# A change to a kernel

A Trainium2 kernel in raw Bass. Each change is traced through the code before it is run; then its result is given, and at the end why.

## The inputs

From the reference program:

~~~python
kernel_name = 'mk_dlrm_tower_d1_rec_r8_7601f8'
~~~

The reference program's inputs, by name, type and shape:

~~~text
dense_ctx: float32 [1024, 16]
ids: int32 [1024, 39]
tbl_0: float32 [12500, 16]
tbl_1: float32 [12500, 16]
tbl_2: float32 [125000, 16]
tbl_3: float32 [125000, 16]
tbl_4: float32 [125000, 16]
tbl_5: float32 [1000, 16]
tbl_6: float32 [1250, 16]
tbl_7: float32 [12500, 16]
tbl_8: float32 [1000, 16]
tbl_9: float32 [125000, 16]
tbl_10: float32 [1250, 16]
tbl_11: float32 [12500, 16]
tbl_12: float32 [1250, 16]
tbl_13: float32 [12500, 16]
tbl_14: float32 [125000, 16]
tbl_15: float32 [12500, 16]
tbl_16: float32 [125000, 16]
tbl_17: float32 [1000, 16]
tbl_18: float32 [125000, 16]
tbl_19: float32 [1250, 16]
tbl_20: float32 [125000, 16]
tbl_21: float32 [1000, 16]
tbl_22: float32 [12500, 16]
tbl_23: float32 [125000, 16]
tbl_24: float32 [12500, 16]
tbl_25: float32 [1000, 16]
tbl_26: float32 [12500, 16]
tbl_27: float32 [1000, 16]
tbl_28: float32 [1250, 16]
tbl_29: float32 [12500, 16]
tbl_30: float32 [12500, 16]
tbl_31: float32 [1000, 16]
tbl_32: float32 [1250, 16]
tbl_33: float32 [1250, 16]
tbl_34: float32 [125000, 16]
tbl_35: float32 [1250, 16]
tbl_36: float32 [125000, 16]
tbl_37: float32 [1250, 16]
tbl_38: float32 [125000, 16]
W_top1: float32 [208, 512]
b_top1: float32 [512]
W_top2: float32 [512, 256]
b_top2: float32 [256]
W_top3: float32 [256, 1]
L0_rec_W0: float32 [1521, 128]
L0_rec_W1: float32 [2496, 128]
~~~

## The kernel

This version passes the check below. Parts that the changes do not touch are left out, as marked.

~~~python
from contextlib import ExitStack
import numpy as np
import concourse.bass as bass
from concourse import mybir
FIELDS, DIM, BATCH = 39, 16, 1024
HALF, WIDE = 64, 128
DENSE, TOP1, TOP2 = 16, 512, 256
P = 128
U = 512
S = U // DIM
UNITS = BATCH // S
RU = 4
ROUNDS = UNITS // RU
RS = RU * S
FB, FG = P // S, 10
EB = 6
CYC = 3
PAIR0 = FIELDS * CYC
NEAR, FAR = 4, 3
TILES0 = NEAR + FAR
HOP = 20
ROWS = FIELDS + HOP + CYC - 1
STORED = FB * FG
WRAPS = [(STORED, 0, 1, S, P), (STORED + FB - 1, 1, 5, 0, P), (STORED + 5 * FB - 1, 5, 6, 0, (ROWS - STORED - 5 * FB + 1) * S)]
GI, SI = 8, 5
GJ, TJ = 16, 4
DVE_LO = (2, 2, 2, 3)
POOL_LO = (2, 2, 1, 0)
SPLIT = tuple(a + b for a, b in zip(DVE_LO, POOL_LO))
PLAIN = tuple(SI - n for n in SPLIT)
REST = tuple(SI - n for n in DVE_LO)
DMAX, LMAX, SMAX, RMAX = max(DVE_LO), max(POOL_LO), max(SPLIT), max(REST)
NSPLIT, NPLAIN = sum(SPLIT), sum(PLAIN)
S_AT = [sum(SPLIT[:t]) for t in range(TJ)]
P_AT = [sum(PLAIN[:t]) for t in range(TJ)]
POOLED = [t for t in range(TJ) if POOL_LO[t]]
NPOOLED = len(POOLED)
ZR_BUFS, HI_BUFS, LO_BUFS, PLO_BUFS = 3, 3, 2, 2
FIRST_UNITS, POOL_GATHERS = 3, (2, 3, 3, 4)
LATE_NEAR = {1: 1, 2: 0, 3: 0}
DIRECT_DENSE = HALF + DENSE
M1, M2 = TOP1 // P, TOP2 // P
GROUPS = M1 + M2 + 1
FACTORS = [("own", 0, 0), ("hop", 0, 0), ("hid", 0, 0), ("own", 1, 0), ("hid", 0, 1), ("hop", 1, 0),
           ("hid", 0, 2), ("hid", 0, 3), ("own", 2, 0), ("hop", 2, 0)]
for _u in range(1, UNITS):
    _hid = [("hid", _u, t) for t in range(TJ)]
    if _u + 2 < UNITS:
        _n = LATE_NEAR.get(_u, -1) + 1
        FACTORS += _hid[:_n] + [("own", _u + 2, 0)] + _hid[_n:_n + 1] + [("hop", _u + 2, 0)] + _hid[_n + 1:]
    else:
        FACTORS += _hid
FACTOR_AT = {f: k for k, f in enumerate(FACTORS)}
MOVED = [f for f in FACTORS if f[:2] not in (("own", 0), ("hop", 0), ("hid", 0))]
MOVED_AT = {f: k for k, f in enumerate(MOVED)}
def tower(nc, table, ids, id_base, w0_ij, w0_ji, sel_pair, sel_hid, w1_split, w1_plain, dense_t, w_top1, b_top1, w_top2, b_top2,
          w_top3, out):
    f32, f32r, i32 = mybir.dt.float32, mybir.dt.float32r, mybir.dt.int32
    ALU, ACT, AX = mybir.AluOpType, mybir.ActivationFunctionType, mybir.AxisListType
    x_dram = nc.dram_tensor("x_dram", (UNITS, ROWS, U), f32, kind="Internal").ap()
    h_dram = nc.dram_tensor("h_dram", (UNITS, HALF, U), f32, kind="Internal").ap()
    X_UNIT, H_UNIT = ROWS * U, HALF * U
    with ExitStack() as ctx:
        def sb(name, shape, dtype=f32):
            return ctx.enter_context(nc.sbuf_tensor(name, shape, dtype))
        def ps(name, shape):
            return ctx.enter_context(nc.psum_tensor(name, shape, f32))
        def sem(name):
            return ctx.enter_context(nc.semaphore(name))
        w0_sb = sb("w0_sb", [PAIR0, TILES0, WIDE])
# ... lines 71 to 73 left out
        wt1_sb = sb("wt1_sb", [P, 2, TOP1])
        wt2_sb = sb("wt2_sb", [P, M1, TOP2])
        wt3_sb = sb("wt3_sb", [P, M2])
        bt1_sb = sb("bt1_sb", [P, M1])
        bt2_sb = sb("bt2_sb", [P, M2])
# ... lines 79 to 81 left out
        own = sb("own", [PAIR0, U])
        hop = sb("hop", [PAIR0, U])
        near = sb("near", [PAIR0, NEAR, U])
        feat_rep = [sb(f"feat_rep{k}", [P, SI, U]) for k in range(2)]
        hid_rep = [sb(f"hid_rep{k}", [P, TJ, U]) for k in range(2)]
# ... lines 87 to 94 left out
        top0 = low[0:DIRECT_DENSE, :]
        y_sb = low[96:97, :]
        top1 = sb("top1", [P, BATCH])
        h1 = sb("h1", [P, M1, RS])
        h2 = sb("h2", [P, M2, RS])
        pair_pick = hid_rep[0][0:FIELDS, :, :].rearrange("p t u -> p (t u)")[:, 0:(NEAR + 2) * PAIR0].rearrange("p (n l) -> p n l", l=PAIR0)
        hid_pick = hid_rep[0][HALF:P, 2, :].rearrange("p (t l) -> p t l", l=P)
        x_first = hid_rep[0][0:FIELDS, 3, :]
        own_first = hid_rep[1][0:PAIR0, 0, :]
        hop_first = hid_rep[1][0:PAIR0, 1, :]
        w0_back = z0[:, :, 0:WIDE]
        w1_whole = feat_rep[1][:].rearrange("p s u -> p (s u)")[:, 0:NSPLIT * WIDE].rearrange("p (n l) -> p n l", l=WIDE)
        cur0 = ps("cur0", [P, U])
        factor = [ps(f"factor{k}", [P, U]) for k in range(2)]
        wide = ps("wide", [P, DMAX + 1, U])
        zs = wide[:, 0:DMAX, :]
        cur1 = wide[:, DMAX, :]
        mlp_ps = ps("mlp_ps", [P, M1, RS])
        ids_in = sem("ids_in")
        rows_made = sem("rows_made")
        w0_in = sem("w0_in")
        picks_in = sem("picks_in")
        x_first_in = sem("x_first_in")
        pair_spread = sem("pair_spread")
        hid_spread = sem("hid_spread")
        first_moved = sem("first_moved")
        w1_in = sem("w1_in")
        mlp_in = sem("mlp_in")
        w0_folded = sem("w0_folded")
        w1_rounded = sem("w1_rounded")
        w1_parted = sem("w1_parted")
        gathered = [sem(f"gathered{q}") for q in range(EB)]
# ... lines 127 to 133 left out
        z0_made = sem("z0_made")
        zs_made = sem("zs_made")
        zr_made = sem("zr_made")
# ... lines 137 to 148 left out
        sum0_done = sem("sum0_done")
        sum1_done = sem("sum1_done")
        mlp_mm = sem("mlp_mm")
        mlp_act = sem("mlp_act")
        y_stored = sem("y_stored")
        def stored(u):
            return 16 * (1 + len(WRAPS)) * (u // EB + 1) - (16 * len(WRAPS) if u % EB == 0 else 0)
        def h_at(u):
            return 16 * ((u + 1) // 2)
        def near_made(u):
            return 2 * u + 2
        def far_made(u):
            return 2 * u + 3
        def pooled(u, t):
            return NPOOLED * u + POOLED.index(t)
# ... lines 164 to 167 left out
        def _(pool):
            def gather(k):
                u, g = divmod(k, FG)
                q = u % EB
                if u >= EB and g == 0:
                    pool.wait_ge(x_stored[q], stored(u - EB))
                nc.gpsimd.indirect_dma_start(
                    emb[q][:, g, :], None, table,
                    bass.IndirectOffsetOnAxis(ids_sb[:, k:k + 1], 0)).then_inc(gathered[q], 16)
            def make_plo(u, t):
                n, k = TJ * u + t, pooled(u, t)
                pool.wait_ge(phi_made, k + 1)
                if k >= PLO_BUFS:
                    pool.wait_ge(plo_used, k - PLO_BUFS + 1)
                nc.gpsimd.tensor_tensor(z_plo[k % PLO_BUFS][:, 0:POOL_LO[t], :], zr[n % ZR_BUFS][:, 0:POOL_LO[t], :],
                                        z_hi[n % HI_BUFS][:, DVE_LO[t]:SPLIT[t], :].bitcast(f32), ALU.subtract).then_inc(plo_made, 1)
            pool.wait_ge(rows_made, 1)
            for k in range(FIRST_UNITS * FG):
                gather(k)
            k = FIRST_UNITS * FG
            for u in range(UNITS):
                for t in range(TJ):
                    if t in POOLED:
                        make_plo(u, t)
                    for _ in range(POOL_GATHERS[t]):
                        if k < min(u + EB, UNITS) * FG:
                            gather(k)
                            k += 1
        @block.sync
        def _(sp):
            sp.dma_start(ids_sb[:], ids).then_inc(ids_in, 16)
            sp.dma_start(base_sb[:], id_base).then_inc(ids_in, 16)
            sp.dma_start(w0_sb[:], w0_ij).then_inc(w0_in, 16)
            sp.dma_start(w0_back, w0_ji).then_inc(w0_in, 16)
            sp.dma_start(pair_pick, sel_pair).then_inc(picks_in, 16)
            sp.dma_start(hid_pick, sel_hid).then_inc(picks_in, 16)
            sp.dma_start(w1_whole, w1_split).then_inc(w1_in, 16)
            sp.dma_start(w1_sb[:], w1_plain).then_inc(w1_in, 16)
            def store_x(u):
                q = u % EB
                sp.wait_ge(gathered[q], 16 * FG * (u // EB + 1))
                sp.dma_start(bass.AP(x_dram.tensor, u * X_UNIT, [[DIM, P], [FB * U, FG], [1, DIM]]),
                             emb[q][:, :, :]).then_inc(x_stored[q], 16)
                for row, g0, g1, p0, p1 in WRAPS if u else []:
                    sp.dma_start(bass.AP(x_dram.tensor, u * X_UNIT + row * U, [[DIM, p1 - p0], [FB * U, g1 - g0], [1, DIM]]),
                                 emb[q][p0:p1, g0:g1, :]).then_inc(x_stored[q], 16)
            def load_first():
                sp.wait_ge(x_stored[0], stored(0))
                sp.dma_start(x_first, bass.AP(x_dram.tensor, 0, [[U, FIELDS], [1, U]])).then_inc(x_first_in, 16)
            def load_pair(u):
                sp.wait_ge(x_stored[u % EB], stored(u))
                if u > 1:
                    sp.wait_ge(factor_moved, MOVED_AT["hop", u - 1, 0] + 1)
                sp.dma_start(own[:], bass.AP(x_dram.tensor, u * X_UNIT, [
                    [U, FIELDS], [0, CYC], [1, U]])).then_inc(own_in, 16)
                if u > 1:
                    sp.wait_ge(z0_made, far_made(u - 1))
                sp.dma_start(near[:], bass.AP(x_dram.tensor, u * X_UNIT, [
                    [U, FIELDS], [NEAR * U, CYC], [1, NEAR * U]])).then_inc(near_in, 16)
                sp.dma_start(hop[:], bass.AP(x_dram.tensor, u * X_UNIT + HOP * U, [
                    [U, FIELDS], [U, CYC], [1, U]])).then_inc(hop_in, 16)
            def load_feat(u):
                if u == 1:
                    sp.wait_ge(w1_parted, 1)
                if u >= 2:
                    sp.wait_ge(zr_made, TJ * (u - 1))
                sp.dma_start(feat_rep[u % 2][:], bass.AP(x_dram.tensor, u * X_UNIT, [
                    [0, GJ], [SI * U, GI], [1, SI * U]])).then_inc(feat_in[u % 2], 16)
            def store_hidden(u):
                sp.wait_ge(act0_done, u + 1)
                sp.dma_start(bass.AP(h_dram.tensor, u * H_UNIT, [[U, HALF], [1, U]]),
                             act0[u % 2][HALF:, :]).then_inc(h_stored[u % 2], 16)
            def load_hidden(u):
                if u == 1:
                    sp.wait_ge(z0_made, far_made(0))
                elif u == 2:
                    sp.wait_ge(pair_spread, NEAR + 2)
                    sp.wait_ge(hid_spread, TJ)
                elif u > 2:
                    sp.wait_ge(factor_moved, MOVED_AT["hid", u - 2, TJ - 1] + 1)
                sp.wait_ge(h_stored[u % 2], h_at(u))
                sp.dma_start(hid_rep[u % 2][:], bass.AP(h_dram.tensor, u * H_UNIT, [
                    [TJ * U, GJ], [0, GI], [1, TJ * U]])).then_inc(hid_in[u % 2], 16)
            def load_tower():
                sp.dma_start(wt1_sb[0:HALF, 0, :], w_top1[0:HALF, :]).then_inc(mlp_in, 16)
                sp.dma_start(wt1_sb[:, 1, :], w_top1[HALF:HALF + P, :]).then_inc(mlp_in, 16)
                sp.dma_start(wt1_sb[HALF:DIRECT_DENSE, 0, :], w_top1[HALF + P:, :]).then_inc(mlp_in, 16)
                sp.dma_start(wt2_sb[:], w_top2.rearrange("(k p) m -> p k m", p=P)).then_inc(mlp_in, 16)
                sp.dma_start(wt3_sb[:], w_top3).then_inc(mlp_in, 16)
                sp.dma_start(bt1_sb[:], b_top1).then_inc(mlp_in, 16)
                sp.dma_start(bt2_sb[:], b_top2).then_inc(mlp_in, 16)
                sp.dma_start(top0[HALF:DIRECT_DENSE, :], dense_t).then_inc(mlp_in, 16)
            store_x(0)
            load_first()
            load_feat(0)
            store_x(1)
            load_pair(1)
            store_x(2)
            load_feat(1)
            load_pair(2)
            load_hidden(1)
            for u in range(UNITS):
                if u > max(LATE_NEAR) and u + 3 < UNITS:
                    store_x(u + 3)
                if 0 < u < UNITS - 1:
                    load_feat(u + 1)
                    load_hidden(u + 1)
                if u <= max(LATE_NEAR):
                    store_x(u + 3)
                if u + 3 < UNITS:
                    load_pair(u + 3)
                if u + 2 < UNITS:
                    store_hidden(u + 2)
                if u == 3:
                    load_tower()
            sp.wait_ge(mlp_act, GROUPS * ROUNDS)
            sp.dma_start(out.rearrange("b o -> o b"), y_sb[:]).then_inc(y_stored, 16)
            sp.wait_ge(y_stored, 16)
        @block.scalar
        def _(act):
            act.wait_ge(w1_in, 32)
            nc.scalar.activation(w1_hi[:], w1_whole, ACT.Copy).then_inc(w1_rounded, 1)
            def relu0(u):
                act.wait_ge(cur0_done, u + 1)
                if u == 2:
                    act.wait_ge(hid_spread, TJ)
                elif u > 2:
                    act.wait_ge(h_stored[u % 2], h_at(u - 2))
                if u >= 2:
                    act.wait_ge(sum0_done, u - 1)
                nc.scalar.activation(act0[u % 2][:], cur0[:], ACT.Relu).then_inc(act0_done, 1)
            def relu1(u):
                act.wait_ge(lo_used, TJ * (u + 1))
                if u >= 2:
                    act.wait_ge(sum1_done, u - 1)
                nc.scalar.activation(act1[u % 2][:], cur1, ACT.Relu).then_inc(act1_done, 1)
            def round_hi(u, t):
                n = TJ * u + t
                act.wait_ge(zs_made, n + 1)
                if n >= HI_BUFS:
                    act.wait_ge(hi_used, n - HI_BUFS + 1)
                    act.wait_ge(plo_made, pooled_to(n - HI_BUFS))
                nc.scalar.activation(z_hi[n % HI_BUFS][:, 0:DVE_LO[t], :], zs[:, 0:DVE_LO[t], :], ACT.Copy).then_inc(hi_made, 1)
            def round_phi(u, t):
                n = TJ * u + t
                act.wait_ge(zr_made, n + 1)
                nc.scalar.activation(z_hi[n % HI_BUFS][:, DVE_LO[t]:SPLIT[t], :], zr[n % ZR_BUFS][:, 0:POOL_LO[t], :], ACT.Copy).then_inc(phi_made, 1)
# ... lines 315 to 332 left out
            def move(*f):
                move_factor(FACTOR_AT[f])
            def mlp1(r):
                act.wait_ge(mlp_mm, 3 * r + 1)
                for m in range(M1):
                    nc.scalar.activation(h1[:, m, :], mlp_ps[:, m, :], ACT.Relu, bias=bt1_sb[:, m:m + 1]).then_inc(mlp_act, 1)
            def mlp2(r):
                act.wait_ge(mlp_mm, 3 * r + 2)
                for m in range(M2):
                    nc.scalar.activation(h2[:, m, :], mlp_ps[:, m, :], ACT.Relu, bias=bt2_sb[:, m:m + 1]).then_inc(mlp_act, 1)
            def mlp3(r):
                act.wait_ge(mlp_mm, 3 * r + 3)
                nc.scalar.activation(y_sb[:, r * RS:(r + 1) * RS], mlp_ps[0:1, M2, :], ACT.Copy).then_inc(mlp_act, 1)
            def store_hidden(u):
                act.wait_ge(act0_done, u + 1)
                act.dma_start(bass.AP(h_dram.tensor, u * H_UNIT, [[U, HALF], [1, U]]),
                              act0[u % 2][HALF:, :]).then_inc(h_stored[u % 2], 16)
            def tower_step(u):
                r, q = u // RU - 1, u % RU
                if r >= 0 and q == 1:
                    act.wait_ge(mlp_in, 16 * 8)
                    mlp1(r)
                elif r >= 0 and q == 2:
                    mlp2(r)
                elif r >= 0 and q == 3:
                    mlp3(r)
            def unit_first():
                act.wait_ge(pair_spread, 1)
                nc.scalar.activation(own_first, factor[0][0:PAIR0, :], ACT.Copy).then_inc(first_moved, 1)
                act.wait_ge(pair_spread, 2)
                nc.scalar.activation(hop_first, factor[1][0:PAIR0, :], ACT.Copy).then_inc(first_moved, 1)
                relu0(0)
                move("own", 1, 0)
                round_hi(0, 0)
                round_phi(0, 0)
                move("hop", 1, 0)
                round_hi(0, 1)
                round_phi(0, 1)
                round_hi(0, 2)
                relu0(1)
                store_hidden(1)
                round_phi(0, 2)
                move("own", 2, 0)
                round_hi(0, 3)
                move("hop", 2, 0)
                relu0(2)
                move("hid", 1, 0)
            def unit_late(u):
                if LATE_NEAR[u] == 1:
                    move("hid", u, 1)
                    round_hi(u, 0)
                    relu1(u - 1)
                    round_phi(u, 0)
                    move("own", u + 2, 0)
                    round_hi(u, 1)
                    move("hid", u, 2)
                    round_phi(u, 1)
                    move("hop", u + 2, 0)
                    round_hi(u, 2)
                    move("hid", u, 3)
                    round_phi(u, 2)
                    round_hi(u, 3)
                else:
                    round_hi(u, 0)
                    relu1(u - 1)
                    move("own", u + 2, 0)
                    round_phi(u, 0)
                    move("hid", u, 1)
                    move("hop", u + 2, 0)
                    round_hi(u, 1)
                    move("hid", u, 2)
                    round_phi(u, 1)
                    move("hid", u, 3)
                    round_hi(u, 2)
                    round_phi(u, 2)
                    round_hi(u, 3)
                relu0(u + 2)
                if u + 1 not in LATE_NEAR:
                    move("own", u + 3, 0)
                move("hid", u + 1, 0)
            def unit(u):
                round_hi(u, 0)
                relu1(u - 1)
                if u < UNITS - 2:
                    move("hop", u + 2, 0)
                round_phi(u, 0)
                move("hid", u, 1)
                round_hi(u, 1)
                move("hid", u, 2)
                round_phi(u, 1)
                move("hid", u, 3)
                if u < UNITS - 2:
                    relu0(u + 2)
                tower_step(u)
                round_hi(u, 2)
                round_phi(u, 2)
                round_hi(u, 3)
                if u + 3 < UNITS:
                    move("own", u + 3, 0)
                if u + 1 < UNITS:
                    move("hid", u + 1, 0)
# ... lines 434 to 437 left out
                else:
                    unit(u)
            relu1(UNITS - 1)
            mlp1(ROUNDS - 1)
            mlp2(ROUNDS - 1)
            mlp3(ROUNDS - 1)
        @block.vector
        def _(dve):
            dve.wait_ge(ids_in, 32)
            nc.vector.tensor_tensor(ids_sb[:].rearrange("p (u g) -> p u g", g=FG), ids_sb[:].rearrange("p (u g) -> p u g", g=FG),
                                    base_sb[:].unsqueeze(1).broadcast_to([P, UNITS, FG]), ALU.add).then_inc(rows_made, 1)
            dve.wait_ge(w0_in, 32)
            nc.vector.tensor_tensor(w0_sb[:], w0_sb[:], w0_back, ALU.add).then_inc(w0_folded, 1)
            dve.wait_ge(w1_rounded, 1)
            nc.vector.tensor_tensor(w1_lo[:], w1_whole, w1_hi[:].bitcast(f32), ALU.subtract).then_inc(w1_parted, 1)
            def times(out, left, right, n):
                return nc.vector.tensor_tensor(out, left, right.unsqueeze(1).broadcast_to([right.shape[0], n, U]), ALU.mult)
            def make_z0_first():
                dve.wait_ge(w0_folded, 1)
                dve.wait_ge(first_moved, 1)
                dve.wait_ge(pair_spread, 4)
                times(z0[:, 0:2, :], wide[0:PAIR0, 0:2, :], own_first, 2).then_inc(z0_made, 1)
                dve.wait_ge(pair_spread, 6)
                times(z0[:, 2:NEAR, :], wide[0:PAIR0, 2:NEAR, :], own_first, NEAR - 2).then_inc(z0_made, 1)
                dve.wait_ge(first_moved, 2)
                times(z0[:, NEAR:, :], wide[0:PAIR0, 0:FAR, :], hop_first, FAR).then_inc(z0_made, 1)
            def make_z0_near(u):
                dve.wait_ge(near_in, 16 * u)
                dve.wait_ge(factor_moved, MOVED_AT["own", u, 0] + 1)
                dve.wait_ge(cur0_done, u)
                times(z0[:, 0:NEAR, :], near[:], factor[FACTOR_AT["own", u, 0] % 2][0:PAIR0, :], NEAR).then_inc(z0_made, 1)
            def make_z0_far(u):
                dve.wait_ge(factor_moved, MOVED_AT["hop", u, 0] + 1)
                times(z0[:, NEAR:, :], near[:, 0:FAR, :], factor[FACTOR_AT["hop", u, 0] % 2][0:PAIR0, :], FAR).then_inc(z0_made, 1)
            def make_products(u, t):
                n, k = TJ * u + t, FACTOR_AT["hid", u, t]
                if u:
                    dve.wait_ge(factor_moved, MOVED_AT["hid", u, t] + 1)
                else:
                    dve.wait_ge(hid_spread, t + 1)
                if n:
                    dve.wait_ge(lo_made, n)
                else:
                    dve.wait_ge(z0_made, far_made(0))
                times(zs[:, 0:DVE_LO[t], :], feat_rep[u % 2][:, 0:DVE_LO[t], :], factor[k % 2][:], DVE_LO[t]).then_inc(zs_made, 1)
                if n >= ZR_BUFS:
                    dve.wait_ge(zr_used, n - ZR_BUFS + 1)
                    dve.wait_ge(plo_made, pooled_to(n - ZR_BUFS))
                times(zr[n % ZR_BUFS][:, 0:REST[t], :], feat_rep[u % 2][:, DVE_LO[t]:, :], factor[k % 2][:], REST[t]).then_inc(zr_made, 1)
            def make_lo(u, t):
                n = TJ * u + t
                dve.wait_ge(hi_made, n + 1)
                if n >= LO_BUFS:
                    dve.wait_ge(lo_used, n - LO_BUFS + 1)
                nc.vector.tensor_tensor(z_lo[n % LO_BUFS][:, 0:DVE_LO[t], :], zs[:, 0:DVE_LO[t], :],
                                        z_hi[n % HI_BUFS][:, 0:DVE_LO[t], :].bitcast(f32), ALU.subtract).then_inc(lo_made, 1)
            def sum0(u):
                dve.wait_ge(act0_done, u + 1)
                nc.vector.tensor_reduce(top0[0:HALF, u * S:(u + 1) * S], act0[u % 2][0:HALF, :].rearrange("p (s d) -> p s d", d=DIM), AX.X, ALU.add).then_inc(sum0_done, 1)
            def sum1(u):
                dve.wait_ge(act1_done, u + 1)
                nc.vector.tensor_reduce(top1[:, u * S:(u + 1) * S], act1[u % 2][:].rearrange("p (s d) -> p s d", d=DIM), AX.X, ALU.add).then_inc(sum1_done, 1)
            def unit_first():
                make_z0_first()
                sum0(0)
                dve.wait_ge(feat_in[0], 16)
                make_products(0, 0)
                make_lo(0, 0)
                make_z0_near(1)
                make_products(0, 1)
                make_lo(0, 1)
                make_z0_far(1)
                make_products(0, 2)
                make_lo(0, 2)
                make_products(0, 3)
                make_z0_near(2)
                make_lo(0, 3)
                make_z0_far(2)
                sum0(1)
            def unit_late(u):
                dve.wait_ge(feat_in[u % 2], 16 * (u // 2 + 1))
                for t in range(TJ):
                    make_products(u, t)
                    make_lo(u, t)
                    if t == LATE_NEAR[u]:
                        make_z0_near(u + 2)
                    elif t == LATE_NEAR[u] + 1:
                        make_z0_far(u + 2)
                        sum1(u - 1)
                    if t == 0 and u < 3:
                        sum0(u + 1)
                if LATE_NEAR[u] == 0:
                    sum0(u + 2)
            def unit(u):
                ahead = u < UNITS - 2
                if ahead:
                    make_z0_near(u + 2)
                dve.wait_ge(feat_in[u % 2], 16 * (u // 2 + 1))
                make_products(u, 0)
                make_lo(u, 0)
                if ahead:
                    make_z0_far(u + 2)
                make_products(u, 1)
                make_lo(u, 1)
                sum1(u - 1)
                make_products(u, 2)
                make_lo(u, 2)
                make_products(u, 3)
                if ahead:
                    sum0(u + 2)
                make_lo(u, 3)
# ... lines 549 to 554 left out
            sum1(UNITS - 1)
        @block.tensor
        def _(pe):
            def spread_pair():
                pe.wait_ge(picks_in, 32)
                pe.wait_ge(x_first_in, 16)
                for k in range(2):
                    nc.tensor.matmul(factor[k][0:PAIR0, :], pair_pick[:, NEAR + k, :], x_first, start=True, stop=True).then_inc(pair_spread, 1)
                for t in range(NEAR):
                    nc.tensor.matmul(wide[0:PAIR0, t, :], pair_pick[:, t, :], x_first, start=True, stop=True).then_inc(pair_spread, 1)
            def spread_hid(t):
                if t == 0:
                    pe.wait_ge(act0_done, 1)
                elif t == TJ - 1:
                    pe.wait_ge(z0_made, far_made(1))
                else:
                    pe.wait_ge(zr_made, t)
                nc.tensor.matmul(factor[FACTOR_AT["hid", 0, t] % 2][:], hid_pick[:, t, :], act0[0][HALF:, :], start=True, stop=True).then_inc(hid_spread, 1)
            def layer0(u):
                if u:
                    pe.wait_ge(act0_done, u)
                    pe.wait_ge(z0_made, near_made(u))
                for t in range(NEAR):
                    if u == 0 and t % 2 == 0:
                        pe.wait_ge(z0_made, t // 2 + 1)
                    nc.tensor.matmul(cur0[:], w0_sb[:, t, :], z0[:, t, :], start=t == 0, stop=False)
                pe.wait_ge(z0_made, far_made(u))
                for t in range(NEAR, TILES0):
                    last = nc.tensor.matmul(cur0[:], w0_sb[:, t, :], z0[:, t, :], start=False, stop=t == TILES0 - 1)
                last.then_inc(cur0_done, 1)
            def pool_lo(u, t):
                n, k = TJ * u + t, pooled(u, t)
                pe.wait_ge(plo_made, k + 1)
                for s in range(POOL_LO[t]):
                    last = nc.tensor.matmul(cur1, w1_hi[:, S_AT[t] + DVE_LO[t] + s, :], z_plo[k % PLO_BUFS][:, s, :], start=False, stop=False)
                last.then_inc(plo_used, 1)
            def layer1(u):
                for t in range(TJ):
                    n = TJ * u + t
                    if u == 0 and t < 2:
                        spread_hid(t + 1)
                    pe.wait_ge(zr_made, n + 1)
                    if t == 0 and u:
                        pe.wait_ge(act1_done, u)
                    for s in range(PLAIN[t]):
                        last = nc.tensor.matmul(cur1, w1_sb[:, P_AT[t] + s, :], zr[n % ZR_BUFS][:, POOL_LO[t] + s, :],
                                                start=t == 0 and s == 0, stop=False)
                    last.then_inc(zr_used, 1)
                    pe.wait_ge(hi_made, n + 1)
                    for s in range(SPLIT[t]):
                        if s == DVE_LO[t]:
                            pe.wait_ge(phi_made, pooled(u, t) + 1)
                        nc.tensor.matmul(cur1, w1_hi[:, S_AT[t] + s, :], z_hi[n % HI_BUFS][:, s, :], start=False, stop=False)
                        last = nc.tensor.matmul(cur1, w1_lo[:, S_AT[t] + s, :], z_hi[n % HI_BUFS][:, s, :], start=False, stop=False)
                    last.then_inc(hi_used, 1)
                    if t - 1 in POOLED:
                        pool_lo(u, t - 1)
                    pe.wait_ge(lo_made, n + 1)
                    for s in range(DVE_LO[t]):
                        last = nc.tensor.matmul(cur1, w1_hi[:, S_AT[t] + s, :], z_lo[n % LO_BUFS][:, s, :], start=False,
                                                stop=t == TJ - 1 and s == DVE_LO[t] - 1)
                    last.then_inc(lo_used, 1)
                    if u == 0 and t == 1:
                        layer0(1)
                        spread_hid(3)
                    elif u == 0 and t == 3:
                        layer0(2)
                    elif u in LATE_NEAR and t == LATE_NEAR[u] + 1:
                        layer0(u + 2)
            def mlp1(r):
                pe.wait_ge(mlp_in, 16 * 8)
                pe.wait_ge(sum0_done, RU * r + RU)
                pe.wait_ge(sum1_done, RU * r + RU)
                if r:
                    pe.wait_ge(mlp_act, GROUPS * r)
                for m in range(M1):
                    for part, src in enumerate((top0, top1)):
                        last = nc.tensor.matmul(mlp_ps[:, m, :], wt1_sb[0:src.shape[0], part, m * P:(m + 1) * P],
                                                src[:, r * RS:(r + 1) * RS], start=part == 0, stop=part == 1)
                last.then_inc(mlp_mm, 1)
            def mlp2(r):
                pe.wait_ge(mlp_act, GROUPS * r + M1)
                for m in range(M2):
                    for k in range(M1):
                        last = nc.tensor.matmul(mlp_ps[:, m, :], wt2_sb[:, k, m * P:(m + 1) * P], h1[:, k, :],
                                                start=k == 0, stop=k == M1 - 1)
                last.then_inc(mlp_mm, 1)
            def mlp3(r):
                pe.wait_ge(mlp_act, GROUPS * r + M1 + M2)
                for k in range(M2):
                    last = nc.tensor.matmul(mlp_ps[0:1, M2, :], wt3_sb[:, k:k + 1], h2[:, k, :],
                                            start=k == 0, stop=k == M2 - 1)
                last.then_inc(mlp_mm, 1)
            pe.wait_ge(w0_folded, 1)
            pe.wait_ge(gathered[0], 16 * FG)
            for _ in range(6):
                nc.tensor.matmul(mlp_ps[:].rearrange("p m n -> p (m n)"), w0_sb[:, 0, :], w0_sb[:, 0:U // WIDE, :], start=True, stop=True)
            spread_pair()
            layer0(0)
            spread_hid(0)
            pe.wait_ge(w1_parted, 1)
            for u in range(UNITS):
                r, q = u // RU - 1, u % RU
                if r >= 0 and q == 1:
# ... lines 659 to 663 left out
                if max(LATE_NEAR) < u < UNITS - 2:
                    layer0(u + 2)
                layer1(u)
            mlp1(ROUNDS - 1)
            mlp2(ROUNDS - 1)
            mlp3(ROUNDS - 1)
def pair_rows():
    ij = np.full((FIELDS, CYC, TILES0), -1)
    ji = ij.copy()
    def pair(i, c, t, a, b, far):
        if far <= FIELDS // 2:
            ij[i, c, t] = a * FIELDS + b
            if far:
                ji[i, c, t] = b * FIELDS + a
    for i in range(FIELDS):
        for c in range(CYC):
            for t in range(NEAR):
                pair(i, c, t, i, (i + NEAR * c + t) % FIELDS, NEAR * c + t)
            for t in range(FAR):
                pair(i, c, NEAR + t, (i + HOP + c) % FIELDS, (i + NEAR * c + t) % FIELDS, HOP + c - NEAR * c - t)
    return ij.reshape(PAIR0, TILES0), ji.reshape(PAIR0, TILES0)
def picks():
    row = np.arange(PAIR0)
    i, c = row // CYC, row % CYC
    pair = np.zeros((FIELDS, NEAR + 2, PAIR0), np.float32)
    for t in range(NEAR):
        pair[(i + NEAR * c + t) % FIELDS, t, row] = 1
    pair[i, NEAR, row] = 1
    pair[(i + HOP + c) % FIELDS, NEAR + 1, row] = 1
    p = np.arange(P)
    hid = np.zeros((HALF, TJ, P), np.float32)
    for t in range(TJ):
        hid[p // GI * TJ + t, t, p] = 1
    return pair, hid
def kernel(**inputs):
    import concourse.bacc as bacc
    from concourse.bass_utils import run_bass_kernel_spmd
    a = {k: np.asarray(v) for k, v in inputs.items()}
    tables = [a[f"tbl_{f}"] for f in range(FIELDS)]
    begin = np.cumsum([0] + [t.shape[0] for t in tables])[:FIELDS].astype(np.int32)
    fields = np.append(np.arange(FIELDS), 0)
    ids = a["ids"][:, fields].reshape(UNITS, S, FG, FB).transpose(3, 1, 0, 2).reshape(P, UNITS * FG)
    id_base = np.repeat(begin[fields].reshape(FG, FB).T, S, axis=0)
    w0 = a["L0_rec_W0"]
    w0 = np.concatenate([np.concatenate([w0[:, HALF:], w0[:, :HALF]], 1), np.zeros((1, WIDE), w0.dtype)])
    ij, ji = pair_rows()
    sel_pair, sel_hid = picks()
    w1 = a["L0_rec_W1"].reshape(FIELDS, HALF, WIDE)
    w1 = np.concatenate([w1, np.zeros((GI * SI - FIELDS, HALF, WIDE), w1.dtype)])
    w1 = w1.reshape(GI, SI, GJ, TJ, WIDE).transpose(2, 0, 3, 1, 4).reshape(P, TJ, SI, WIDE)
    w1_split = np.concatenate([w1[:, t, :SPLIT[t]] for t in range(TJ)], 1)
    w1_plain = np.concatenate([w1[:, t, SPLIT[t]:] for t in range(TJ)], 1)
    arrays = {
        "table": np.concatenate(tables), "ids": ids, "id_base": id_base,
        "w0_ij": w0[ij], "w0_ji": w0[ji], "sel_pair": sel_pair, "sel_hid": sel_hid, "w1_split": w1_split, "w1_plain": w1_plain, "dense_t": a["dense_ctx"].T,
        "w_top1": a["W_top1"], "w_top2": a["W_top2"],
        "b_top1": a["b_top1"].reshape(-1, P).T, "b_top2": a["b_top2"].reshape(-1, P).T,
        "w_top3": a["W_top3"].reshape(-1, P).T,
    }
    arrays = {k: np.ascontiguousarray(v) for k, v in arrays.items()}
    nc = bacc.Bacc("TRN2", target_bir_lowering=False, num_devices=1)
    aps = {k: nc.dram_tensor(k, v.shape, mybir.dt.from_np(v.dtype), kind="ExternalInput").ap() for k, v in arrays.items()}
    out = nc.dram_tensor("out", (BATCH, 1), mybir.dt.float32, kind="ExternalOutput").ap()
    tower(nc, out=out, **aps)
    r = run_bass_kernel_spmd(nc, [arrays], core_ids=[0])
    return r.results[0]["out"]
~~~

## The check

Each version is built for the chip and then run in the instruction-level simulator with its race detector on. The run must end, and the outputs must be finite and agree with the reference within bounds. A version can fail by a data race, a semaphore race, a deadlock, NaN or inf, wrong values, a read of memory that it has not written, or a refusal by the build. The simulator fills memory that was never written with NaN and refuses most reads of bytes that still belong to an earlier tile.

## Change 1, to the kernel above

~~~diff
--- before.py
+++ after.py
@@ -36,13 +36,12 @@
 POOLED = [t for t in range(TJ) if POOL_LO[t]]
 NPOOLED = len(POOLED)
 ZR_BUFS, HI_BUFS, LO_BUFS, PLO_BUFS = 3, 3, 2, 2
-FIRST_UNITS, POOL_GATHERS = 3, (2, 3, 3, 4)
+FIRST_GATHERS, UNIT0_GATHERS, POOL_GATHERS = 32, (3, 5, 3, 4), (2, 3, 3, 4)
 LATE_NEAR = {1: 1, 2: 0, 3: 0}
 DIRECT_DENSE = HALF + DENSE
 M1, M2 = TOP1 // P, TOP2 // P
 GROUPS = M1 + M2 + 1
-FACTORS = [("own", 0, 0), ("hop", 0, 0), ("hid", 0, 0), ("own", 1, 0), ("hid", 0, 1), ("hop", 1, 0),
-           ("hid", 0, 2), ("hid", 0, 3), ("own", 2, 0), ("hop", 2, 0)]
+FACTORS = [("hid", 0, 0), ("hid", 0, 1), ("own", 1, 0), ("hop", 1, 0), ("hid", 0, 2), ("hid", 0, 3), ("own", 2, 0), ("hop", 2, 0)]
 for _u in range(1, UNITS):
     _hid = [("hid", _u, t) for t in range(TJ)]
     if _u + 2 < UNITS:
@@ -51,9 +50,9 @@
     else:
         FACTORS += _hid
 FACTOR_AT = {f: k for k, f in enumerate(FACTORS)}
-MOVED = [f for f in FACTORS if f[:2] not in (("own", 0), ("hop", 0), ("hid", 0))]
+MOVED = [f for f in FACTORS if f[:2] != ("hid", 0)]
 MOVED_AT = {f: k for k, f in enumerate(MOVED)}
-def tower(nc, table, ids, id_base, w0_ij, w0_ji, sel_pair, sel_hid, w1_split, w1_plain, dense_t, w_top1, b_top1, w_top2, b_top2,
+def tower(nc, table, ids, id_base, w0_ij, w0_ji, sel_near, sel_hid, w1_split, w1_plain, dense_t, w_top1, b_top1, w_top2, b_top2,
           w_top3, out):
     f32, f32r, i32 = mybir.dt.float32, mybir.dt.float32r, mybir.dt.int32
     ALU, ACT, AX = mybir.AluOpType, mybir.ActivationFunctionType, mybir.AxisListType
@@ -97,11 +96,10 @@
         top1 = sb("top1", [P, BATCH])
         h1 = sb("h1", [P, M1, RS])
         h2 = sb("h2", [P, M2, RS])
-        pair_pick = hid_rep[0][0:FIELDS, :, :].rearrange("p t u -> p (t u)")[:, 0:(NEAR + 2) * PAIR0].rearrange("p (n l) -> p n l", l=PAIR0)
+        near_pick = hid_rep[0][0:PAIR0, 0, 0:NEAR * PAIR0].rearrange("p (n l) -> p n l", l=PAIR0)
         hid_pick = hid_rep[0][HALF:P, 2, :].rearrange("p (t l) -> p t l", l=P)
-        x_first = hid_rep[0][0:FIELDS, 3, :]
-        own_first = hid_rep[1][0:PAIR0, 0, :]
-        hop_first = hid_rep[1][0:PAIR0, 1, :]
+        hop_first = hid_rep[0][0:PAIR0, 1, :]
+        own_first = hid_rep[0][0:PAIR0, 3, :]
         w0_back = z0[:, :, 0:WIDE]
         w1_whole = feat_rep[1][:].rearrange("p s u -> p (s u)")[:, 0:NSPLIT * WIDE].rearrange("p (n l) -> p n l", l=WIDE)
         cur0 = ps("cur0", [P, U])
@@ -110,14 +108,19 @@
         zs = wide[:, 0:DMAX, :]
         cur1 = wide[:, DMAX, :]
         mlp_ps = ps("mlp_ps", [P, M1, RS])
+        top1_ps = [cur0[:, 0:RS], factor[0][:, 0:RS], factor[1][:, 0:RS], mlp_ps[:, 0, :]]
+        top2_ps = [zs[:, 0, 0:RS], zs[:, 1, 0:RS]]
+        y_ps = zs[0:1, 2, 0:RS]
+        LAST = ROUNDS - 1
+        LAST_AT = LAST * RS
         ids_in = sem("ids_in")
         rows_made = sem("rows_made")
         w0_in = sem("w0_in")
         picks_in = sem("picks_in")
-        x_first_in = sem("x_first_in")
-        pair_spread = sem("pair_spread")
+        own_first_in = sem("own_first_in")
+        hop_first_in = sem("hop_first_in")
+        near_spread = sem("near_spread")
         hid_spread = sem("hid_spread")
-        first_moved = sem("first_moved")
         w1_in = sem("w1_in")
         mlp_in = sem("mlp_in")
         w0_folded = sem("w0_folded")
@@ -150,9 +153,11 @@
         sum1_done = sem("sum1_done")
         mlp_mm = sem("mlp_mm")
         mlp_act = sem("mlp_act")
+        last_mm = sem("last_mm")
+        last_act = sem("last_act")
         y_stored = sem("y_stored")
         def stored(u):
-            return 16 * (1 + len(WRAPS)) * (u // EB + 1) - (16 * len(WRAPS) if u % EB == 0 else 0)
+            return 16 * (1 + len(WRAPS)) * (u // EB + 1)
         def h_at(u):
             return 16 * ((u + 1) // 2)
         def near_made(u):
@@ -182,14 +187,14 @@
                 nc.gpsimd.tensor_tensor(z_plo[k % PLO_BUFS][:, 0:POOL_LO[t], :], zr[n % ZR_BUFS][:, 0:POOL_LO[t], :],
                                         z_hi[n % HI_BUFS][:, DVE_LO[t]:SPLIT[t], :].bitcast(f32), ALU.subtract).then_inc(plo_made, 1)
             pool.wait_ge(rows_made, 1)
-            for k in range(FIRST_UNITS * FG):
+            for k in range(FIRST_GATHERS):
                 gather(k)
-            k = FIRST_UNITS * FG
+            k = FIRST_GATHERS
             for u in range(UNITS):
                 for t in range(TJ):
                     if t in POOLED:
                         make_plo(u, t)
-                    for _ in range(POOL_GATHERS[t]):
+                    for _ in range(POOL_GATHERS[t] if u else UNIT0_GATHERS[t]):
                         if k < min(u + EB, UNITS) * FG:
                             gather(k)
                             k += 1
@@ -199,7 +204,7 @@
             sp.dma_start(base_sb[:], id_base).then_inc(ids_in, 16)
             sp.dma_start(w0_sb[:], w0_ij).then_inc(w0_in, 16)
             sp.dma_start(w0_back, w0_ji).then_inc(w0_in, 16)
-            sp.dma_start(pair_pick, sel_pair).then_inc(picks_in, 16)
+            sp.dma_start(near_pick, sel_near).then_inc(picks_in, 16)
             sp.dma_start(hid_pick, sel_hid).then_inc(picks_in, 16)
             sp.dma_start(w1_whole, w1_split).then_inc(w1_in, 16)
             sp.dma_start(w1_sb[:], w1_plain).then_inc(w1_in, 16)
@@ -208,12 +213,13 @@
                 sp.wait_ge(gathered[q], 16 * FG * (u // EB + 1))
                 sp.dma_start(bass.AP(x_dram.tensor, u * X_UNIT, [[DIM, P], [FB * U, FG], [1, DIM]]),
                              emb[q][:, :, :]).then_inc(x_stored[q], 16)
-                for row, g0, g1, p0, p1 in WRAPS if u else []:
+                for row, g0, g1, p0, p1 in WRAPS:
                     sp.dma_start(bass.AP(x_dram.tensor, u * X_UNIT + row * U, [[DIM, p1 - p0], [FB * U, g1 - g0], [1, DIM]]),
                                  emb[q][p0:p1, g0:g1, :]).then_inc(x_stored[q], 16)
             def load_first():
                 sp.wait_ge(x_stored[0], stored(0))
-                sp.dma_start(x_first, bass.AP(x_dram.tensor, 0, [[U, FIELDS], [1, U]])).then_inc(x_first_in, 16)
+                sp.dma_start(own_first, bass.AP(x_dram.tensor, 0, [[U, FIELDS], [0, CYC], [1, U]])).then_inc(own_first_in, 16)
+                sp.dma_start(hop_first, bass.AP(x_dram.tensor, HOP * U, [[U, FIELDS], [U, CYC], [1, U]])).then_inc(hop_first_in, 16)
             def load_pair(u):
                 sp.wait_ge(x_stored[u % EB], stored(u))
                 if u > 1:
@@ -238,10 +244,9 @@
                 sp.dma_start(bass.AP(h_dram.tensor, u * H_UNIT, [[U, HALF], [1, U]]),
                              act0[u % 2][HALF:, :]).then_inc(h_stored[u % 2], 16)
             def load_hidden(u):
-                if u == 1:
+                if u == 2:
                     sp.wait_ge(z0_made, far_made(0))
-                elif u == 2:
-                    sp.wait_ge(pair_spread, NEAR + 2)
+                    sp.wait_ge(near_spread, NEAR)
                     sp.wait_ge(hid_spread, TJ)
                 elif u > 2:
                     sp.wait_ge(factor_moved, MOVED_AT["hid", u - 2, TJ - 1] + 1)
@@ -262,25 +267,23 @@
             load_feat(0)
             store_x(1)
             load_pair(1)
+            load_feat(1)
             store_x(2)
-            load_feat(1)
             load_pair(2)
             load_hidden(1)
             for u in range(UNITS):
-                if u > max(LATE_NEAR) and u + 3 < UNITS:
+                if u + 3 < UNITS:
                     store_x(u + 3)
                 if 0 < u < UNITS - 1:
                     load_feat(u + 1)
                     load_hidden(u + 1)
-                if u <= max(LATE_NEAR):
-                    store_x(u + 3)
                 if u + 3 < UNITS:
                     load_pair(u + 3)
                 if u + 2 < UNITS:
                     store_hidden(u + 2)
                 if u == 3:
                     load_tower()
-            sp.wait_ge(mlp_act, GROUPS * ROUNDS)
+            sp.wait_ge(last_act, GROUPS)
             sp.dma_start(out.rearrange("b o -> o b"), y_sb[:]).then_inc(y_stored, 16)
             sp.wait_ge(y_stored, 16)
         @block.scalar
@@ -357,25 +360,20 @@
                 elif r >= 0 and q == 3:
                     mlp3(r)
             def unit_first():
-                act.wait_ge(pair_spread, 1)
-                nc.scalar.activation(own_first, factor[0][0:PAIR0, :], ACT.Copy).then_inc(first_moved, 1)
-                act.wait_ge(pair_spread, 2)
-                nc.scalar.activation(hop_first, factor[1][0:PAIR0, :], ACT.Copy).then_inc(first_moved, 1)
                 relu0(0)
-                move("own", 1, 0)
                 round_hi(0, 0)
                 round_phi(0, 0)
+                round_hi(0, 1)
+                move("own", 1, 0)
+                round_phi(0, 1)
                 move("hop", 1, 0)
-                round_hi(0, 1)
-                round_phi(0, 1)
                 round_hi(0, 2)
+                round_phi(0, 2)
                 relu0(1)
                 store_hidden(1)
-                round_phi(0, 2)
                 move("own", 2, 0)
                 round_hi(0, 3)
                 move("hop", 2, 0)
-                relu0(2)
                 move("hid", 1, 0)
             def unit_late(u):
                 if LATE_NEAR[u] == 1:
@@ -383,6 +381,8 @@
                     round_hi(u, 0)
                     relu1(u - 1)
                     round_phi(u, 0)
+                    if u == 1:
+                        relu0(2)
                     move("own", u + 2, 0)
                     round_hi(u, 1)
                     move("hid", u, 2)
@@ -438,9 +438,14 @@
                 else:
                     unit(u)
             relu1(UNITS - 1)
-            mlp1(ROUNDS - 1)
-            mlp2(ROUNDS - 1)
-            mlp3(ROUNDS - 1)
+            for m in range(M1):
+                act.wait_ge(last_mm, m + 1)
+                nc.scalar.activation(h1[:, m, :], top1_ps[m], ACT.Relu, bias=bt1_sb[:, m:m + 1]).then_inc(last_act, 1)
+            for m in range(M2):
+                act.wait_ge(last_mm, M1 + m + 1)
+                nc.scalar.activation(h2[:, m, :], top2_ps[m], ACT.Relu, bias=bt2_sb[:, m:m + 1]).then_inc(last_act, 1)
+            act.wait_ge(last_mm, GROUPS)
+            nc.scalar.activation(y_sb[:, LAST_AT:], y_ps, ACT.Copy).then_inc(last_act, 1)
         @block.vector
         def _(dve):
             dve.wait_ge(ids_in, 32)
@@ -454,12 +459,12 @@
                 return nc.vector.tensor_tensor(out, left, right.unsqueeze(1).broadcast_to([right.shape[0], n, U]), ALU.mult)
             def make_z0_first():
                 dve.wait_ge(w0_folded, 1)
-                dve.wait_ge(first_moved, 1)
-                dve.wait_ge(pair_spread, 4)
+                dve.wait_ge(own_first_in, 16)
+                dve.wait_ge(near_spread, 2)
                 times(z0[:, 0:2, :], wide[0:PAIR0, 0:2, :], own_first, 2).then_inc(z0_made, 1)
-                dve.wait_ge(pair_spread, 6)
+                dve.wait_ge(near_spread, NEAR)
                 times(z0[:, 2:NEAR, :], wide[0:PAIR0, 2:NEAR, :], own_first, NEAR - 2).then_inc(z0_made, 1)
-                dve.wait_ge(first_moved, 2)
+                dve.wait_ge(hop_first_in, 16)
                 times(z0[:, NEAR:, :], wide[0:PAIR0, 0:FAR, :], hop_first, FAR).then_inc(z0_made, 1)
             def make_z0_near(u):
                 dve.wait_ge(near_in, 16 * u)
@@ -503,8 +508,8 @@
                 dve.wait_ge(feat_in[0], 16)
                 make_products(0, 0)
                 make_lo(0, 0)
+                make_products(0, 1)
                 make_z0_near(1)
-                make_products(0, 1)
                 make_lo(0, 1)
                 make_z0_far(1)
                 make_products(0, 2)
@@ -555,20 +560,21 @@
             sum1(UNITS - 1)
         @block.tensor
         def _(pe):
-            def spread_pair():
+            def keep_warm(n):
+                for _ in range(n):
+                    nc.tensor.matmul(mlp_ps[:].rearrange("p m n -> p (m n)"), w0_sb[:, 0, :], w0_sb[:, 0:U // WIDE, :], start=True, stop=True)
+            def spread_near():
                 pe.wait_ge(picks_in, 32)
-                pe.wait_ge(x_first_in, 16)
-                for k in range(2):
-                    nc.tensor.matmul(factor[k][0:PAIR0, :], pair_pick[:, NEAR + k, :], x_first, start=True, stop=True).then_inc(pair_spread, 1)
+                pe.wait_ge(own_first_in, 16)
                 for t in range(NEAR):
-                    nc.tensor.matmul(wide[0:PAIR0, t, :], pair_pick[:, t, :], x_first, start=True, stop=True).then_inc(pair_spread, 1)
+                    nc.tensor.matmul(wide[0:PAIR0, t, :], near_pick[:, t, :], own_first, start=True, stop=True).then_inc(near_spread, 1)
             def spread_hid(t):
-                if t == 0:
+                if t < 2:
                     pe.wait_ge(act0_done, 1)
-                elif t == TJ - 1:
+                elif t == 2:
+                    pe.wait_ge(z0_made, near_made(1))
+                else:
                     pe.wait_ge(z0_made, far_made(1))
-                else:
-                    pe.wait_ge(zr_made, t)
                 nc.tensor.matmul(factor[FACTOR_AT["hid", 0, t] % 2][:], hid_pick[:, t, :], act0[0][HALF:, :], start=True, stop=True).then_inc(hid_spread, 1)
             def layer0(u):
                 if u:
@@ -591,8 +597,6 @@
             def layer1(u):
                 for t in range(TJ):
                     n = TJ * u + t
-                    if u == 0 and t < 2:
-                        spread_hid(t + 1)
                     pe.wait_ge(zr_made, n + 1)
                     if t == 0 and u:
                         pe.wait_ge(act1_done, u)
@@ -600,6 +604,8 @@
                         last = nc.tensor.matmul(cur1, w1_sb[:, P_AT[t] + s, :], zr[n % ZR_BUFS][:, POOL_LO[t] + s, :],
                                                 start=t == 0 and s == 0, stop=False)
                     last.then_inc(zr_used, 1)
+                    if u == UNITS - 1 and t == TJ - 1:
+                        last_top0()
                     pe.wait_ge(hi_made, n + 1)
                     for s in range(SPLIT[t]):
                         if s == DVE_LO[t]:
@@ -615,12 +621,18 @@
                                                 stop=t == TJ - 1 and s == DVE_LO[t] - 1)
                     last.then_inc(lo_used, 1)
                     if u == 0 and t == 1:
+                        spread_hid(2)
+                        spread_hid(3)
                         layer0(1)
-                        spread_hid(3)
                     elif u == 0 and t == 3:
                         layer0(2)
                     elif u in LATE_NEAR and t == LATE_NEAR[u] + 1:
                         layer0(u + 2)
+            def last_top0():
+                pe.wait_ge(sum0_done, UNITS)
+                pe.wait_ge(mlp_act, GROUPS * LAST)
+                for m in range(M1):
+                    nc.tensor.matmul(top1_ps[m], wt1_sb[0:DIRECT_DENSE, 0, m * P:(m + 1) * P], top0[:, LAST_AT:], start=True, stop=False)
             def mlp1(r):
                 pe.wait_ge(mlp_in, 16 * 8)
                 pe.wait_ge(sum0_done, RU * r + RU)
@@ -646,13 +658,14 @@
                                             start=k == 0, stop=k == M2 - 1)
                 last.then_inc(mlp_mm, 1)
             pe.wait_ge(w0_folded, 1)
-            pe.wait_ge(gathered[0], 16 * FG)
-            for _ in range(6):
-                nc.tensor.matmul(mlp_ps[:].rearrange("p m n -> p (m n)"), w0_sb[:, 0, :], w0_sb[:, 0:U // WIDE, :], start=True, stop=True)
-            spread_pair()
+            pe.wait_ge(w1_parted, 1)
+            keep_warm(8)
+            spread_near()
             layer0(0)
+            keep_warm(1)
             spread_hid(0)
-            pe.wait_ge(w1_parted, 1)
+            spread_hid(1)
+            keep_warm(2)
             for u in range(UNITS):
                 r, q = u // RU - 1, u % RU
                 if r >= 0 and q == 1:
@@ -664,9 +677,19 @@
                 if max(LATE_NEAR) < u < UNITS - 2:
                     layer0(u + 2)
                 layer1(u)
-            mlp1(ROUNDS - 1)
-            mlp2(ROUNDS - 1)
-            mlp3(ROUNDS - 1)
+            pe.wait_ge(sum1_done, UNITS)
+            for m in range(M1):
+                nc.tensor.matmul(top1_ps[m], wt1_sb[:, 1, m * P:(m + 1) * P], top1[:, LAST_AT:], start=False, stop=True).then_inc(last_mm, 1)
+            for k in range(M1):
+                pe.wait_ge(last_act, k + 1)
+                for m in range(M2):
+                    part = nc.tensor.matmul(top2_ps[m], wt2_sb[:, k, m * P:(m + 1) * P], h1[:, k, :], start=k == 0, stop=k == M1 - 1)
+                    if k == M1 - 1:
+                        part.then_inc(last_mm, 1)
+            for k in range(M2):
+                pe.wait_ge(last_act, M1 + k + 1)
+                last = nc.tensor.matmul(y_ps, wt3_sb[:, k:k + 1], h2[:, k, :], start=k == 0, stop=k == M2 - 1)
+            last.then_inc(last_mm, 1)
 def pair_rows():
     ij = np.full((FIELDS, CYC, TILES0), -1)
     ji = ij.copy()
@@ -685,16 +708,14 @@
 def picks():
     row = np.arange(PAIR0)
     i, c = row // CYC, row % CYC
-    pair = np.zeros((FIELDS, NEAR + 2, PAIR0), np.float32)
+    near = np.zeros((PAIR0, NEAR, PAIR0), np.float32)
     for t in range(NEAR):
-        pair[(i + NEAR * c + t) % FIELDS, t, row] = 1
-    pair[i, NEAR, row] = 1
-    pair[(i + HOP + c) % FIELDS, NEAR + 1, row] = 1
+        near[(i + NEAR * c + t) % FIELDS * CYC + c, t, row] = 1
     p = np.arange(P)
     hid = np.zeros((HALF, TJ, P), np.float32)
     for t in range(TJ):
         hid[p // GI * TJ + t, t, p] = 1
-    return pair, hid
+    return near, hid
 def kernel(**inputs):
     import concourse.bacc as bacc
     from concourse.bass_utils import run_bass_kernel_spmd
@@ -707,7 +728,7 @@
     w0 = a["L0_rec_W0"]
     w0 = np.concatenate([np.concatenate([w0[:, HALF:], w0[:, :HALF]], 1), np.zeros((1, WIDE), w0.dtype)])
     ij, ji = pair_rows()
-    sel_pair, sel_hid = picks()
+    sel_near, sel_hid = picks()
     w1 = a["L0_rec_W1"].reshape(FIELDS, HALF, WIDE)
     w1 = np.concatenate([w1, np.zeros((GI * SI - FIELDS, HALF, WIDE), w1.dtype)])
     w1 = w1.reshape(GI, SI, GJ, TJ, WIDE).transpose(2, 0, 3, 1, 4).reshape(P, TJ, SI, WIDE)
@@ -715,7 +736,7 @@
     w1_plain = np.concatenate([w1[:, t, SPLIT[t]:] for t in range(TJ)], 1)
     arrays = {
         "table": np.concatenate(tables), "ids": ids, "id_base": id_base,
-        "w0_ij": w0[ij], "w0_ji": w0[ji], "sel_pair": sel_pair, "sel_hid": sel_hid, "w1_split": w1_split, "w1_plain": w1_plain, "dense_t": a["dense_ctx"].T,
+        "w0_ij": w0[ij], "w0_ji": w0[ji], "sel_near": sel_near, "sel_hid": sel_hid, "w1_split": w1_split, "w1_plain": w1_plain, "dense_t": a["dense_ctx"].T,
         "w_top1": a["W_top1"], "w_top2": a["W_top2"],
         "b_top1": a["b_top1"].reshape(-1, P).T, "b_top2": a["b_top2"].reshape(-1, P).T,
         "w_top3": a["W_top3"].reshape(-1, P).T,
~~~

### Trace

1. Hunks in order.
   - Gather counts: 32 first, then (3,5,3,4) in unit 0.
   - `FACTORS`/`MOVED` lose own/hop of unit 0 and are reordered.
   - `near_pick`, `own_first` and `hop_first` lie in `hid_rep[0]`.
   - `top1_ps`, `top2_ps` and `y_ps` alias `cur0`, `factor`, `mlp_ps` and `zs`.
   - New semaphores `own_first_in`, `hop_first_in`, `near_spread`, `last_mm`, `last_act`; `stored(0)` counts the wraps.
   - Sync queue: wraps for unit 0, `load_first` as two DMAs, `load_hidden` waits, order of `store_x`, final wait.
   - Scalar and vector: order of unit 0, `relu0(2)` moved into unit 1, a new tail.
   - Tensor: `keep_warm`, `spread_near`, `spread_hid` waits, `last_top0`, a new tail.
   - Host: `picks()` gives a [117,4,117] array.

2. Start-up bytes in `hid_rep[0]`: `near_pick` is slot 0, partitions 0-116, 4*117=468 of 512 columns. `hop_first` is slot 1 and `own_first` slot 3. `hid_pick` is slot 2, partitions 64-127. They are disjoint. Does `load_hidden(2)` overwrite them too early? It waits `z0_made` 3 (vector reads of own and hop), `near_spread` 4 and `hid_spread` 4 (tensor reads), so every reader is covered. `hid_rep[1]` holds nothing at start, which accounts for the wait dropped for u=1.

3. Values: `own_first` row 3i+c is x row i; `near` has its 1 at `(i+4c+t)%39*3+c`, so column 3i+c picks field (i+4c+t)%39. `hop_first` reads rows 20+i+c, up to 60, and `ROWS` is 61. Who writes rows 40-60 of unit 0? The wraps give 40-42, 43-58 and 59-60, now issued for u=0. `stored(0)`=16*4=64 matches four DMAs on `x_stored[0]`, and unit 6 gathers wait that 64 before reusing `emb[0]`.

4. Factor banks: k0 hid00, k1 hid01, k2 own1, k3 hop1, k4 hid02, k5 hid03, k6 own2, k7 hop2. Even k use bank 0. `spread_hid(2)` overwrites own1 and waits `near_made(1)`=4; `spread_hid(3)` overwrites hop1 and waits `far_made(1)`=5. Both match the last reader. Own1 over hid00 relies on `move_factor`, whose lines are partly left out; own2 over hid02 was already this kind of replacement in the old list. `MOVED` comes out as own1, hop1, own2, hop2 as before, so `MOVED_AT` numbers stand.

5. Can unit 0 stall?
   - Tensor: `spread_near`, `layer0(0)`, hid 0 and 1 after `act0_done` 1.
   - Vector: products(0,0), lo(0,0), products(0,1) with `hid_spread` 2, then `make_z0_near(1)` wants `factor_moved` 1.
   - Scalar does round_hi(0,1) and then moves own1; from vector both need only zs/zr already made, and own1 also needs its load. Then hop1 after round_phi(0,1) with `zr_made` 2.
   - Tensor at t=1 needs `lo_made` 2, and vector makes lo(0,1) before z0_far(1). Then hid 2, hid 3 and `layer0(1)` run with `z0_made` 4 and 5.
   - Products(0,2) has `hid_spread` 3; round_phi(0,2), relu0(1) has `cur0_done` 2. Own2, round_hi(0,3) and hop2 follow, each served by vector's matching order.

   No circle appears.

6. `relu0(2)` now sits after round_phi(1,0), while vector calls `sum0(2)` after lo(1,0). Does either need the other first? relu0(2) needs `cur0_done` 3, `hid_spread` 4 and `sum0_done` 1. `layer0(2)` runs at u=0,t=3 with `z0_made` 6 and 7. relu1(0) needs `lo_used` 4. All come earlier. `make_z0_near(3)` comes after t=1, later than sum0(2), and `layer0(3)` waits `act0_done` 3. Order holds.

7. Sync queue against gathers: 32 first, 47 after unit 0, 59 after unit 1, 71 after unit 2.
   - `store_x(2)` needs 30 and `store_x(3)` 40.
   - `store_x(4)` at u=1 needs 50: reached after plo(1,1), which needs feat and hidden of unit 1 only, both already loaded.
   - `store_x(5)` at u=2 needs 60: the first gather after plo(2,0). That needs `load_feat(2)` and `load_hidden(2)`, issued at u=1, and own4, from `load_pair(4)` also at u=1.
   - `store_x(6)` at u=3 needs 70, within unit 2's 71. `store_x(7)` at u=4 needs 80 of 83.
   - Later units are capped at (u+6)*10, and gathers of unit u+5 wait on `store_x(u-1)`, issued at u-4.

   The earlier stores therefore never outrun the pool queue.

8. `load_feat(1)` before `store_x(2)`: x of unit 1 was awaited in `load_pair(1)`, and `w1_parted` covers both readers of `w1_whole`. `keep_warm` reads `w0_sb` after `w0_folded` and writes only `mlp_ps`, unused by others until `mlp1`; same-engine matmuls complete in order, per the Trainium skill's TensorE page. The dropped `gathered[0]` wait guarded no bytes.

9. Near spread banks: vector reads wide 0-1 after `near_spread` 2 while tensor writes 2-3, distinct banks. Wide bank 3 is `cur1`; its last spread reader finishes before `z0_made` 3, hence before `zr_made` 1, which layer1 awaits. Products(0,0) overwrites zs only after `z0_made` 3.

10. `last_top0` at u=31,t=3 writes four distinct banks with start=True.
    - `cur0`: `sum0_done` 32 implies relu0(31) read it.
    - `factor[0]`, `factor[1]`: `zr_made` 128 was awaited just above, and it follows the zs product of the same t, so the last vector readers are done.
    - `mlp_ps`: `mlp_act` 49 means mlp3(6) has read it; tensor issues mlp3(6) by the round scheme at u=31 (the call lines are partly left out), and scalar reads it in `tower_step(31)` before round_hi(31,2), so t=3 does not block it.

    The open `cur1` group lies in another bank. By the Trainium skill's PSUM page a first matmul clears bits of its own bank only, so the later start=False halves add correctly.

11. Tail: `sum1_done` 32, then four matmuls raise `last_mm` 1..4. Scalar reads bank m while tensor writes others. `top2_ps` in zs banks 0,1 starts after `last_act` 1, which follows relu1(31) and `lo_used` 128, so round_hi and make_lo have left zs. `y_ps` is bank 2 (`DMAX`=3), while scalar may read bank 1. `last_mm` reaches 4+2+1=7, `last_act` 4+2+1=7. Old readers of `h1` and `h2` ended by `mlp_mm` 21, awaited in mlp3(6). `y_sb` columns 896-1023 are written once; earlier ones are ordered through `mlp_act` 49, `last_mm` and `last_act` 7 to the output DMA.

12. Weighing: no printed line leaves a stale read, shared bank or unmet count. The riskiest new access is `last_top0` writing both factor banks inside layer1(31), closed by `pe.wait_ge(zr_made, n + 1)` at n=127. The remaining doubt is the unseen bank wait in `move_factor` for own1 over hid00. The forecast is a pass.

Verdict before the run: it passes the check (chance of passing: 87 in 100).

### Result

The version passed the check. It also gave the right result on a Trainium2 chip.

## Why change 1 passed

A near version failed with a semaphore race:

~~~text
SemaphoreRace: PE (I-4898) waits for semaphore $113 gathered0 >= 112, which can be met by Pool (I-55) (incremented it to 16), Pool (I-58) (incremented it to 32), Pool (I-61) (incremented it to 48), Pool (I-64) (incremented it to 64), Pool (I-67) (incremented it to 80), Pool (I-70) (incremented it to 96), Pool (I-73) (incremented it to 112) and also by Pool (I-64) (incremented it to 64), Pool (I-67) (incremented it to 80), Pool (I-70) (incremented it to 96), Pool (I-73) (incremented it to 112), Pool (I-76) (incremented it to 128), Pool (I-79) (incremented it to 144), Pool (I-82) (incremented it to 160): on hardware the wait may pass after either.
~~~

From that version to this one:

~~~diff
--- before.py
+++ after.py
@@ -659,5 +659,5 @@
                 last.then_inc(mlp_mm, 1)
             pe.wait_ge(w0_folded, 1)
-            pe.wait_ge(gathered[0], 16 * (FG - 3))
+            pe.wait_ge(w1_parted, 1)
             keep_warm(8)
             spread_near()
@@ -667,5 +667,4 @@
             spread_hid(1)
             keep_warm(2)
-            pe.wait_ge(w1_parted, 1)
             for u in range(UNITS):
                 r, q = u // RU - 1, u % RU
~~~

The near version's tensor queue waited `pe.wait_ge(gathered[0], 16 * (FG - 3))`, that is 112, while ten gathers of unit 0 each add 16 to reach 160. The message states the rule: seven increments can come from I-55 to I-73 or from I-64 to I-82, so different increments can meet the wait. The Trainium skill's DMA page agrees that when DMAs in flight share a semaphore, a partial count does not tell which data has landed.

The passing version replaces that line with `pe.wait_ge(w1_parted, 1)`. That semaphore gets one increment, from the vector subtraction, so only one increment can meet it. The hoisted wait closes no circle: the chain is `w1_in` 32, then the scalar rounding, then `w1_parted`. None of it needs a tensor result, and both weight loads precede the first `store_x` on the sync queue.

Dropping the gather wait loses no data order. `spread_near` waits `own_first_in` 16, and that load follows `x_stored[0]` at 64, which follows `sp.wait_ge(gathered[q], 16 * FG * (u // EB + 1))`, the full 160. The later `w1_parted` wait was then redundant and could go. The tail reuse of PSUM is closed separately: `cur0`, `factor` and `mlp_ps` by the `zr_made` 128, `sum0_done` 32 and `mlp_act` 49 waits, and the `zs` banks by the `hi_made` 128 and `lo_made` 128 waits in `layer1(31)`.

The trace in hindsight. The forecast was right. Step 8 comes closest, noting that the dropped `gathered[0]` wait guarded no bytes; steps 10 and 11 close the tail. No step tests whether `w1_parted`, moved to the front of the tensor queue, can stall; it cannot.

Step 7 is false in "needs feat and hidden of unit 1 only": in unit 1 the scalar queue runs `move("own", u + 2, 0)` before `round_phi(u, 1)`, so plo(1,1) also stands behind own 3. Its `load_pair(3)` is issued at u=0, ahead of `store_x(4)`, so the conclusion holds. Step 1 is also wrong that `MOVED` loses entries and is reordered: the old filter already left out own and hop of unit 0, and step 4 rightly finds its order unchanged.

Steps 4 and 5 rest on `move_factor`, partly left out; the pass settles that doubt for the simulator, and the reported chip result was right.

To carry over. When a warm-up wait is retimed, check that each increment its threshold leaves out is ordered after the wait or after the increments that the wait counts, or use a single-increment semaphore whose producer chain never needs the waiting engine.
